# A change to a kernel

A Trainium2 kernel in Tile for eight cores. Each change is traced through the code before it is run; then its result is given, and at the end why.

## The inputs

From the reference program:

~~~python
kernel_name = 'mk_prb_d2_jaxref_r8_2454fa'
~~~

The reference program's inputs, by name, type and shape, before any split over the cores:

~~~text
L0_attn_x: bfloat16 [2, 1024, 128]
L0_attn_Wq: bfloat16 [128, 1024]
L0_attn_bq: bfloat16 [1024]
L0_attn_Wkv: bfloat16 [128, 256]
L0_attn_bkv: bfloat16 [256]
L0_attn_Wo: bfloat16 [1024, 128]
L0_ffn_router_w: bfloat16 [128, 14]
L0_ffn_w1: bfloat16 [14, 128, 256]
L0_ffn_b1: bfloat16 [14, 256]
L0_ffn_w2: bfloat16 [14, 256, 128]
L0_ffn_b2: bfloat16 [14, 128]
L1_attn_W_in: bfloat16 [128, 512]
L1_attn_W_delta: bfloat16 [256, 256]
L1_attn_b_delta: bfloat16 [256]
L1_attn_W_B: bfloat16 [256, 16]
L1_attn_W_C: bfloat16 [256, 16]
L1_attn_A_log: bfloat16 [256, 16]
L1_attn_D_param: bfloat16 [256]
L1_attn_W_out: bfloat16 [256, 128]
L1_ffn_gate_w: bfloat16 [8, 128]
L1_ffn_w1: bfloat16 [8, 512, 128]
L1_ffn_w2: bfloat16 [8, 128, 512]
~~~

## The kernel

This version passes the check below. Parts that the changes do not touch are left out, as marked.

~~~python
import math
import numpy as np
import ml_dtypes
import concourse.bass as bass
from concourse import mybir
F32 = mybir.dt.float32
BF = mybir.dt.bfloat16
ALU = mybir.AluOpType
ACTF = mybir.ActivationFunctionType
AX = mybir.AxisListType
GROUPS = [list(range(8))]
ALL = ("core_a", "core_b", "hbm")
ORDERED = {mybir.EngineType.PE, mybir.EngineType.Activation, mybir.EngineType.DVE, mybir.EngineType.Pool}
LNEXP = "natural_log_exp_and_others"
def input_shard_spec():
    return {
        "L0_attn_x": ("core_a", None, None),
        "L1_attn_W_delta": (None, ("core_b", "hbm")),
        "L1_attn_b_delta": (("core_b", "hbm"),),
        "L1_attn_A_log": (("core_b", "hbm"), None),
        "L1_attn_D_param": (("core_b", "hbm"),),
        "L1_ffn_w1": (ALL, None, None),
        "L1_ffn_w2": (ALL, None, None),
    }
# ... lines 25 to 37 left out
    mis = np.zeros((128, 248), np.float32)
# ... lines 39 to 42 left out
def kernel(tc, ins, outs):
    nc = tc.nc
    T = {k: nc.inline_tensor(v, name="tab_" + k) for k, v in _tables().items()}
    V, S, G, PE = nc.vector, nc.scalar, nc.gpsimd, nc.tensor
    sy = nc.sync
    out = outs[0]
    cbd = nc.dram_tensor("cbd", [8 * 256], BF)
    ohd = nc.dram_tensor("ohd", [14 * 256], BF)
    with tc.manual_schedule(engines=ORDERED), tc.tile_pool(name="w", bufs=1) as wp, tc.tile_pool(name="s", bufs=1) as sp, \
            tc.tile_pool(name="r", bufs=2) as rp, \
            tc.tile_pool(name="ps", bufs=5, space=bass.MemoryType.PSUM) as psp, \
            tc.tile_pool(name="pa", bufs=1, space=bass.MemoryType.PSUM) as pap:
        def ps(shape=(128, 512), dt=F32):
            return psp.tile(list(shape), dt, name="ps", tag="ps")
        j_sy = sy.partition_id() % 4
        b_pe = PE.partition_id() // 4
        j_v = V.partition_id() % 4
        j_g = G.partition_id() % 4
        def table(name):
            tc.keep_in_program_order(S.preload_act_table_set(name))
        table(LNEXP)
        def load(name, shape, src, eng=None):
            t = wp.tile(list(shape), BF, name=name)
# ... lines 66 to 68 left out
        xk = wp.tile([128, 2, 4, 128], BF, name="xk")
# ... lines 70 to 72 left out
        mis = load("mis", (128, 248), T["mis"][:, :], S)
# ... lines 74 to 76 left out
        own = wp.tile([128, 288], BF, name="own")
        sy.dma_start(out=own[:], in_=T["own"][bass.ds(j_sy, 1), :, :])
# ... lines 79 to 85 left out
        dpar = wp.tile([128, 1], BF, name="dpar")
        G.memset(dpar[:], 0.0)
        wout = wp.tile([128, 4, 128], BF, name="wout")
        wno = wp.tile([128, 2, 64], BF, name="wno")
        ident = mis[:, 0:128]
        mask = own[:, 256:288]
        eps = wp.tile([128, 1], F32, name="eps")
        V.memset(eps[:], 1e-5)
        nh = wp.tile([128, 1], F32, name="nh")
        V.memset(nh[:], -0.5)
        junk = wp.tile([128, 512], BF, name="junk")
        V.memset(junk[:], 0.0)
        warm = pap.tile([128, 512], F32, name="warm", tag="yp")
        for _ in range(9):
            PE.matmul(warm[:], lhsT=junk[:, 0:128], rhs=junk[:], start=True, stop=True)
        vv = sp.tile([128, 8, 132], BF, name="vv")
        V.memset(vv[:, :, 128:129], 1.0)
        identf = wp.tile([128, 128], F32, name="identf")
        G.tensor_copy(out=identf[:], in_=ident)
        rwf = sp.tile([128, 14], F32, name="rwf")
        G.tensor_copy(out=rwf[:], in_=rw[:])
        ohT = sp.tile([128, 256], BF, name="ohT")
        G.memset(ohT[:], 0.0)
        xo = sp.tile([128, 2, 128], BF, name="xo")
        for h in range(2):
            G.tensor_copy(out=xo[:, h, :], in_=xk[:, h, bass.ds(j_g, 1), :].rearrange("p o d -> p (o d)"))
        bkf = sp.tile([128, 1], F32, name="bkf")
        G.tensor_copy(out=bkf[:], in_=bk[:])
        bvf = sp.tile([128, 1], F32, name="bvf")
        G.tensor_copy(out=bvf[:], in_=bv[:])
        bqf = sp.tile([128, 8], F32, name="bqf")
        G.tensor_copy(out=bqf[:], in_=bq[:])
        mvk = sp.tile([128, 2, 4, 2], F32, name="mvk")
        rsk = sp.tile([128, 2, 4], F32, name="rsk")
        def ln_stats(xs, mv, nm):
            n = len(xs)
            st = sp.tile([128, n, 6], F32, name="st" + nm)
# ... lines 123 to 126 left out
        def rstd_act(h):
            S.activation(out=rsk[:, h, :], in_=mvk[:, h, :, 1], func=ACTF.Ln, bias=eps[:, 0:1])
            S.activation(out=rsk[:, h, :], in_=rsk[:, h, :], func=ACTF.Exp, scale=-0.5)
        def ln_apply(o, xin, mean, rs, eng=V):
            eng.tensor_scalar(out=o, in0=xin, scalar1=mean, scalar2=rs, op0=ALU.subtract, op1=ALU.mult)
        xnk = sp.tile([128, 2, 4, 128], BF, name="xnk")
        xnT = sp.tile([128, 1024], BF, name="xnT")
        kT = sp.tile([128, 1024], BF, name="kT")
        xno = sp.tile([128, 2, 128], F32, name="xno")
        xnoTf = sp.tile([128, 2, 128], F32, name="xnoTf")
        xnoT = sp.tile([128, 256], BF, name="xnoT")
        def ln_norm(h, eng):
            for g in range(4):
                ln_apply(xnk[:, h, g, :], xk[:, h, g, :], mvk[:, h, g, 0:1], rsk[:, h, g:g + 1], eng)
        def ln_T(h):
            tp = ps((128, 4, 128), BF)
            for g in range(4):
                PE.transpose(tp[:, g, :], xnk[:, h, g, :], ident)
            S.copy(out=xnT[:, h * 512:(h + 1) * 512].rearrange("d (p g) -> d g p", g=4), in_=tp[:])
        def k_mm(h):
            p = ps()
            sl = slice(h * 512, (h + 1) * 512)
            PE.matmul(p[:], lhsT=wkv[:, 0:128], rhs=xnT[:, sl], start=True, stop=False)
            PE.matmul(p[:], lhsT=ident, rhs=peT[:, sl], start=False, stop=True)
            S.activation(out=kT[:, sl], in_=p[:], func=ACTF.Identity, bias=bkf[:, 0:1])
        def v_mm(h):
            p = ps((128, 4, 128))
            for k in range(4):
                kb = 4 * h + k
                PE.matmul(p[:, k, :], lhsT=xnT[:, kb * 128:(kb + 1) * 128], rhs=wkv[:, 128:256], start=True, stop=True)
            S.copy(out=vv[:, 4 * h:4 * h + 4, 0:128], in_=p[:])
        qT = sp.tile([128, 8, 8, 32], BF, name="qT")
        def q_mm(hh, eng):
            p = ps((128, 2, 256))
            for k in range(2):
# ... lines 162 to 173 left out
        scale = 1.0 / math.sqrt(128)
        oT = sp.tile([128, 2, 8, 4, 32], BF, name="oT")
        zall = sp.tile([128, 4, 4], F32, name="zall")
        class Chunk:
# ... lines 178 to 190 left out
            def score(self, n=1):
                c = self.c
                for _ in range(n):
# ... lines 194 to 199 left out
                    pt = rp.tile([128, 512], BF, name="pt", tag="pt", bufs=6)
# ... lines 201 to 205 left out
            def pv(self, n=1):
                if self.oa is None:
                    self.oa = pap.tile([128, 4, 256], F32, name="oa", tag="oa")
                for _ in range(n):
                    kb, pt = self.pend.pop(0)
                    for blk in self.blocks(kb):
                        bank = blk // 2 * 2
                        self.left[bank] -= 1
                        PE.matmul(self.oa[:, blk, 0:129], lhsT=pt[:, blk * 128:(blk + 1) * 128], rhs=vv[:, kb, 0:129],
                                  start=bank not in self.seen, stop=self.left[bank] == 0)
                        self.seen.add(bank)
            def norm(self):
                rz = rp.tile([128, 4, 1], F32, name="rz", tag="rz")
                V.reciprocal(out=rz[:], in_=self.oa[:, :, 128:129])
                self.on = rp.tile([128, 4, 128], BF, name="on", tag="on")
                V.tensor_tensor(out=self.on[:], in0=self.oa[:, :, 0:128], in1=rz[:].to_broadcast([128, 4, 128]),
                                op=ALU.mult)
                V.tensor_copy(out=zall[:, self.c, :], in_=self.oa[:, :, 128])
            def flip(self):
                c = self.c
                p = ps((128, 4, 128), BF)
                for blk in range(4):
                    PE.transpose(p[:, blk, :], self.on[:, blk, :], ident)
                g0 = 2 * (c % 2)
                S.activation(out=oT[:, c // 2, :, g0:g0 + 2, :].rearrange("p h g r -> p g h r"),
                             in_=p[:].rearrange("p b (h r) -> p (b h) r", h=4).rearrange("p (g h) r -> p g h r", g=2),
                             func=ACTF.Identity, bias=bvf[:, 0:1])
        wr = sp.tile([128, 2], F32, name="wr")
        oh = sp.tile([128, 2, 14], F32, name="oh")
        ex = sp.tile([128, 2, 14], F32, name="ex")
        def route():
# ... lines 237 to 239 left out
            mx = sp.tile([128, 2, 1], F32, name="mx")
# ... lines 241 to 243 left out
        def route_w():
            sm = sp.tile([128, 2], F32, name="sm")
            for h in range(2):
                S.activation(out=ex[:, h, :], in_=ex[:, h, :], func=ACTF.Exp, accum_out=sm[:, h:h + 1])
            V.reciprocal(out=wr[:], in_=sm[:])
        def route_T():
            op = ps((14, 2, 128))
            for h in range(2):
                PE.transpose(op[:, h, :], oh[:, h, :], identf[:])
            V.tensor_copy(out=ohT[0:14, :], in_=op[:].rearrange("p a b -> p (a b)"))
            sy.dma_start(out=ohd[:].rearrange("(e t) -> e t", e=14), in_=ohT[0:14, :])
        msk = rp.tile([128, 16, 256], BF, name="msk", tag="dr")[:, 0:14, :]
        xm = rp.tile([128, 16, 256], BF, name="xm", tag="dr")
        def load_msk():
            sy.dma_start(out=msk.rearrange("p e t -> p (e t)"),
                         in_=ohd[:].rearrange("(o f) -> o f", o=1).to_broadcast([128, 14 * 256]))
        hid = []
        def masks(e):
            p = ps((128, 2, 256))
            for k in range(2):
                PE.matmul(p[:, k, :], lhsT=mis[:, e + k:e + k + 1].to_broadcast([128, 128]), rhs=ohT[:],
                          start=True, stop=True)
            V.tensor_tensor(out=xm[:, e:e + 2, :], in0=p[:], in1=xnoT[:].unsqueeze(1).to_broadcast([128, 2, 256]),
                            op=ALU.mult)
        def ffn0_in(e):
            if not hid:
                hid.append(pap.tile([128, 2, 256], F32, name="hid", tag="yp"))
            for k in range(2):
                for c in range(2):
                    PE.matmul(hid[0][:, c, :], lhsT=w10[:, e + k, c::2], rhs=xm[:, e + k, :],
                              start=(e + k + c == 0), stop=False)
            if e == 12:
                for c in range(2):
                    PE.matmul(hid[0][:, c, :], lhsT=b1[:, c::2], rhs=ohT[0:14, :], start=False, stop=c == 1)
        gm = [[sp.tile([128, 14, 128], BF, name=f"gm{c}{h}") for h in range(2)] for c in range(2)]
        gt = sp.tile([128, 2, 256], BF, name="gt")
        def ffn0_act():
            S.activation(out=gt[:], in_=hid[0][:], func=ACTF.Gelu)
        def ffn0_mask(c, h, eng):
            sl = slice(h * 128, (h + 1) * 128)
            eng.tensor_tensor(out=gm[c][h][:], in0=msk[:, :, sl],
                              in1=gt[:, c, sl].unsqueeze(1).to_broadcast([128, 14, 128]), op=ALU.mult)
        x1 = sp.tile([128, 2, 128], F32, name="x1")
        xn1Tf = sp.tile([128, 2, 128], F32, name="xn1Tf")
        xn1T = sp.tile([128, 2, 128], BF, name="xn1T")
        xall = [sp.tile([128, 8, 128], BF, name=f"xall{h}") for h in range(2)]
        xas = {}
        sms = {}
        def x1_moe(h, c):
            if c == 0:
                xas[h] = ps((128, 128))
            p = xas[h]
            for e in range(14):
                PE.matmul(p[:], lhsT=gm[c][h][:, e, :], rhs=w20[:, e, c, :], start=(e == 0 and c == 0), stop=False)
            if c == 1:
                PE.matmul(p[:], lhsT=ohT[0:14, h * 128:(h + 1) * 128], rhs=b2[:], start=False, stop=True)
        def x1_wo(h):
            pw = ps((128, 128))
            for k in range(8):
                PE.matmul(pw[:], lhsT=oT[:, h, k, :, :].rearrange("p g r -> p (g r)"), rhs=wo[:, k, :],
                          start=(k == 0), stop=(k == 7))
            xa = rp.tile([128, 128], F32, name="xa", tag="xa")
            V.tensor_tensor(out=xa[:], in0=pw[:], in1=xo[:, h, :], op=ALU.add)
            sms[h] = xa
        def x1_sum(h):
            V.scalar_tensor_tensor(out=x1[:, h, :], in0=xas[h][:], scalar=wr[:, h:h + 1], in1=sms[h][:],
                                   op0=ALU.mult, op1=ALU.add)
        def x1_norm(h):
            mv = sp.tile([128, 2], F32, name=f"mvx{h}")
            ln_stats([x1[:, h, :]], [mv[:]], f"x{h}")
            rs = sp.tile([128, 1], F32, name=f"rsx{h}")
            V.tensor_scalar(out=rs[:], in0=mv[:, 1:2], scalar1=1e-5, scalar2=None, op0=ALU.add)
            G.tensor_tensor(out=rs[:], in0=rs[:], in1=nh[:], op=ALU.pow)
            xn = rp.tile([128, 128], F32, name="xn1", tag="xn1")
            ln_apply(xn[:], x1[:, h, :], mv[:, 0:1], rs[:, 0:1])
            xas[h] = xn
        def x1_send(h):
            tp = ps((128, 128))
            PE.transpose(tp[:], xas[h][:], identf[:])
            V.tensor_copy(out=xn1T[:, h, :], in_=tp[:])
            with tc.collective(replica_groups=GROUPS, shared_outs=[xall[h][:]], sems=1) as cc:
                (recv,) = cc.sems
                cc.remote_dma_broadcast_einops(xall[h][:], xn1T[:, h, :], remote_sem=recv, repeat="R p f -> S p R f")
                cc.wait_inc(recv, 16, acquire=[xall[h][:]])
            S.copy(out=xn1Tf[:, h, :], in_=tp[:])
        wall = sp.tile([128, 8, 1024], BF, name="wall")
        def send_experts():
            wtp = ps((128, 8, 128), BF)
            for c in range(4):
                PE.transpose(wtp[:, c, :], we1[:, c, :], ident)
            for c in range(4):
                PE.transpose(wtp[:, 4 + c, :], we2[:, c::4], ident)
            wt = sp.tile([128, 1024], BF, name="wt")
            wtpf = wtp[:].rearrange("p a b -> p (a b)")
            S.copy(out=wt[:, 0:512], in_=wtpf[:, 0:512])
            S.copy(out=wt[:, 512:1024], in_=wtpf[:, 512:1024])
            with tc.collective(replica_groups=GROUPS, shared_outs=[wall[:]], sems=1, stream="w") as cc:
                (recv,) = cc.sems
                cc.remote_dma_broadcast_einops(wall[:], wt[:], remote_sem=recv, repeat="R p f -> S p R f")
                cc.wait_inc(recv, 16, acquire=[wall[:]])
        nA = sp.tile([128, 8], F32, name="nA")
        winh = sp.tile([128, 256], BF, name="winh")
        wnoh = sp.tile([128, 2, 64], BF, name="wnoh")
        wbr = sp.tile([128, 2, 8, 16], BF, name="wbr")
        wcr = sp.tile([128, 2, 8, 16], BF, name="wcr")
        dD = sp.tile([128, 64], BF, name="dD")
        sel = sp.tile([128, 64, 16], BF, name="sel")
        self_ = sel[:].rearrange("p d n -> p (d n)")
        def ssm_consts():
            S.activation(out=nA[:], in_=alog[:], func=ACTF.Exp)
            G.tensor_scalar(out=winh[:], in0=win[:], scalar1=0.5, scalar2=None, op0=ALU.mult)
            G.tensor_scalar(out=wnoh[:], in0=wno[:], scalar1=0.5, scalar2=None, op0=ALU.mult)
            G.tensor_copy(out=wbr[:], in_=wb[:].unsqueeze(2).to_broadcast([128, 2, 8, 16]))
            G.tensor_copy(out=wcr[:], in_=wc[:].unsqueeze(2).to_broadcast([128, 2, 8, 16]))
            G.tensor_tensor(out=dD[:], in0=mis[:, 0:64], in1=dpar[:, 0:1].to_broadcast([128, 64]), op=ALU.mult)
            G.tensor_scalar(out=nA[:], in0=nA[:], scalar1=-1.0, scalar2=None, op0=ALU.mult)
        G.tensor_copy(out=sel[:], in_=mis[:, 0:64].unsqueeze(2).to_broadcast([128, 64, 16]))
        dls = [sp.tile([128, 512], BF, name=f"dl{h}") for h in range(2)]
        for h in range(2):
            G.memset(dls[h][:], 0.0)
        st = {}
        def pre_u(h):
            rhs = xall[h][:].rearrange("p (b j) q -> p b q j", b=2)[:, bass.ds(b_pe, 1), :, :].rearrange(
                "p o q j -> p (o q) j")
            uT = rp.tile([128, 2, 512], BF, name="uT", tag="uT")
            uo = rp.tile([128, 512], BF, name="uo", tag="uo")
            if h == 1:
                table("silu_and_others")
            for c in range(3):
# ... lines 373 to 380 left out
                else:
                    th = rp.tile([128, 512], F32, name="th", tag="th", bufs=2)
# ... lines 383 to 386 left out
        def pre_delta(h):
            s = st[h]
            pd = ps()
            for c in range(2):
                PE.matmul(pd[0:64, :], lhsT=wdl[:, c, :], rhs=s["uT"][:, c, :], start=(c == 0), stop=(c == 1))
            e = rp.tile([64, 512], F32, name="spe", tag="spe")
            V.tensor_scalar(out=e[:], in0=pd[0:64, :], scalar1=bdl[:, 0:1], scalar2=40.0, op0=ALU.add, op1=ALU.min)
            S.activation(out=e[:], in_=e[:], func=ACTF.Exp)
            S.activation(out=e[:], in_=e[:], func=ACTF.Ln, bias=1.0)
            s["e"], s["pd"] = e, pd
        def pre_bc(h):
            s = st[h]
            bc = rp.tile([128, 2, 512], BF, name="bc", tag="bc")
            for q, w in enumerate((wbr, wcr)):
                p = ps()
                for c in range(2):
                    PE.matmul(p[:], lhsT=w[:, c, :, :].rearrange("p a b -> p (a b)"), rhs=s["uT"][:, c, :],
                              start=(c == 0), stop=(c == 1))
                S.copy(out=bc[:, q, :], in_=p[:])
            s["bc"] = bc
        def pre_du(h):
            s = st[h]
            dl = dls[h]
            V.scalar_tensor_tensor(out=dl[0:64, :], in0=s["pd"][0:64, :], scalar=bdl[:, 0:1], in1=s["e"][:], op0=ALU.add,
                                   op1=ALU.max)
            du = rp.tile([64, 512], BF, name="du", tag="du")
            V.tensor_tensor(out=du[:], in0=dl[0:64, :], in1=s["uo"][0:64, :], op=ALU.mult)
            dr = rp.tile([128, 8, 512], BF, name="dr", tag="dr")
            s.update(dl=dl, du=du, dr=dr)
            for i in range(2 if h == 0 else 0, 8):
                sy.dma_start(out=dr[:, i, :], in_=du[8 * i:8 * i + 8, :].unsqueeze(1).to_broadcast([8, 16, 512]))
        def pre_d(h):
            yp = pap.tile([128, 512], F32, name="yp", tag="yp")
            PE.matmul(yp[64:128, :], lhsT=dD[:], rhs=st[h]["uo"][:], start=True, stop=False)
            st[h]["yp"] = yp
        def tile_a(h, i):
            s = st[h]
            p = ps()
            PE.matmul(p[:], lhsT=self_[:, i * 128:(i + 1) * 128], rhs=s["dl"][:], start=True, stop=True)
            a = rp.tile([128, 512], F32, name="a", tag="a", bufs=4)
            S.activation(out=a[:], in_=p[:], func=ACTF.Exp, scale=nA[:, i:i + 1])
            if h == 0 and i < 2:
                p = ps()
                PE.matmul(p[:], lhsT=self_[0:64, i * 128:(i + 1) * 128], rhs=s["du"][:], start=True, stop=True)
                S.copy(out=s["dr"][:, i, :], in_=p[:])
            s[i] = a
        def tile_b(h, i):
            s = st[h]
            bb = rp.tile([128, 512], BF, name="bb", tag="bb", bufs=4)
            eng = V if h == 0 and i == 0 else G
            eng.tensor_tensor(out=bb[:], in0=s["dr"][:, i, :], in1=s["bc"][:, 0, :], op=ALU.mult)
            s[i] = (s[i], bb)
        def tile_scan(h, i):
            s = st[h]
            a, bb = s[i]
            hs = rp.tile([128, 512], BF, name="hs", tag="hs", bufs=9)
            V.tensor_tensor_scan(out=hs[:], data0=a[:], data1=bb[:],
                                 initial=0.0 if h == 0 else st[0]["hs"][i][:, 511:512], op0=ALU.mult, op1=ALU.add)
            s["hs"][i] = hs
            hc = rp.tile([128, 512], BF, name="hc", tag="hc", bufs=3)
            V.tensor_tensor(out=hc[:], in0=hs[:], in1=s["bc"][:, 1, :], op=ALU.mult)
            s[i] = hc
        def tile_y(h, i):
            PE.matmul(st[h]["yp"][64:128, :], lhsT=mis[:, 128 + 56 - 8 * i:128 + 120 - 8 * i], rhs=st[h][i][:],
                      start=False, stop=(i == 7))
        yT = [sp.tile([128, 4, 128], BF, name=f"yT{h}") for h in range(2)]
        yall = [sp.tile([128, 8, 512], BF, name=f"yall{h}") for h in range(2)]
        def mamba_out(h):
            s = st[h]
            V.tensor_tensor(out=yT[h][64:128, :, :].rearrange("p j q -> p q j"),
                            in0=s["yp"][64:128, :].rearrange("p (q j) -> p q j", j=4),
                            in1=s["uo"][64:128, :].rearrange("p (q j) -> p q j", j=4), op=ALU.mult)
            with tc.collective(replica_groups=GROUPS, shared_outs=[yall[h][64:128, :, :]], sems=1) as cc:
                (recv,) = cc.sems
                cc.remote_dma_broadcast_einops(yall[h][64:128, :, :], yT[h][64:128, :, :].rearrange("p j q -> p (j q)"),
                                               remote_sem=recv, repeat="R p f -> S p R f")
                cc.wait_inc(recv, 16, acquire=[yall[h][64:128, :, :]])
        cbT = sp.tile([8, 256], BF, name="cbT")
        cbr = sp.tile([128, 8, 256], BF, name="cbr")
        gwf = sp.tile([128, 8], F32, name="gwf")
        gst = {}
        def gate_w():
            gp = ps((128, 8), BF)
            PE.transpose(gp[:], gw[:], mis[0:8, 0:8])
            S.copy(out=gwf[:], in_=gp[:])
        def gate_a(h):
            lp = ps((128, 8))
            PE.matmul(lp[:], lhsT=xn1Tf[:, h, :], rhs=gwf[:], start=True, stop=True)
            lg = rp.tile([128, 8], F32, name="lg", tag="lg")
            S.copy(out=lg[:], in_=lp[:])
            gst[h] = lg
        def gate_b(h):
            lg = gst[h]
            t8 = rp.tile([128, 8], F32, name="t8", tag="t8")
            V.max(out=t8[:], in_=lg[:])
            ge = rp.tile([128, 8], F32, name="ge", tag="ge")
            V.tensor_scalar(out=ge[:], in0=lg[:], scalar1=t8[:, 1:2], scalar2=None, op0=ALU.is_ge)
            V.tensor_scalar(out=lg[:], in0=lg[:], scalar1=t8[:, 0:1], scalar2=None, op0=ALU.subtract)
            S.activation(out=lg[:], in_=lg[:], func=ACTF.Exp)
            gst[h] = (ge, lg)
        def gate_c(h):
            ge, lg = gst[h]
            V.tensor_tensor(out=ge[:], in0=ge[:], in1=lg[:], op=ALU.mult)
            sm = rp.tile([128, 1], F32, name="sm1", tag="sm1")
            V.reduce_sum(out=sm[:], in_=ge[:], axis=AX.X)
            V.reciprocal(out=sm[:], in_=sm[:])
            V.tensor_scalar(out=ge[:], in0=ge[:], scalar1=sm[:, 0:1], scalar2=None, op0=ALU.mult)
        def gate_d(h):
            op = ps((8, 128))
            PE.transpose(op[:], gst[h][0][:], identf[:])
            S.copy(out=cbT[:, h * 128:(h + 1) * 128], in_=op[:])
        xc = sp.tile([128, 8, 256], BF, name="xc")
        def moe_in():
            sy.dma_start(out=cbd[:].rearrange("(e t) -> e t", e=8), in_=cbT[:])
            sy.dma_start(out=cbr[:].rearrange("p e t -> p (e t)"),
                         in_=cbd[:].rearrange("(o f) -> o f", o=1).to_broadcast([128, 2048]))
        def moe_xc():
            V.tensor_tensor(out=xc[:], in0=cbr[:],
                            in1=xn1T[:].rearrange("p h q -> p (h q)").unsqueeze(1).to_broadcast([128, 8, 256]), op=ALU.mult)
        m1 = []
        hts = {}
        def moe_l1(e, half):
            p = ps((128, 2, 256))
            for c in range(2):
                k = half * 2 + c
                PE.matmul(p[:, c, :], lhsT=wall[:, e, k * 128:(k + 1) * 128], rhs=xc[:, e, :], start=True, stop=True)
            ht = rp.tile([128, 2, 256], BF, name="ht", tag="ht", bufs=3)
            S.activation(out=ht[:], in_=p[:], func=ACTF.Relu)
            hts[e, half] = ht
        def moe_l2(e, half):
            if not m1:
                m1.append(pap.tile([128, 2, 128], F32, name="m1", tag="oa"))
            for c in range(2):
                k = half * 2 + c
                for h in range(2):
                    PE.matmul(m1[0][:, h, :], lhsT=hts[e, half][:, c, h * 128:(h + 1) * 128],
                              rhs=wall[:, e, 512 + k * 128:512 + (k + 1) * 128],
                              start=(e == 0 and k == 0 and h == 0), stop=(e == 7 and k == 3 and h == 1))
        base = sp.tile([128, 256], BF, name="base")
        ball = sp.tile([128, 8, 256], BF, name="ball")
        def moe_out():
            V.tensor_tensor(out=base[:], in0=m1[0][:].rearrange("p a b -> p (a b)"),
                            in1=x1[:].rearrange("p a b -> p (a b)"), op=ALU.add)
            with tc.collective(replica_groups=GROUPS, shared_outs=[ball[:]], sems=1, stream="w") as cc:
                (recv,) = cc.sems
                cc.remote_dma_broadcast_einops(ball[:], base[:], remote_sem=recv, repeat="R p f -> S p R f")
                cc.wait_inc(recv, 16, acquire=[ball[:]])
        ov = out[:, :, :].rearrange("b (h q j) d -> b h q j d", h=2, j=4)
        bv4 = ball[:].rearrange("p (b j) (h d) -> p b h j d", b=2, h=2)
        def final(h, b, eng):
            p = ps((128, 4, 128))
            for j in range(4):
                for s in range(4):
                    PE.matmul(p[:, j, :], lhsT=yall[h][64:128, 4 * b + s, j * 128:(j + 1) * 128],
                              rhs=wout[64:128, s, :], start=(s == 0), stop=(s == 3 and eng is V))
                if eng is not V:
                    PE.matmul(p[:, j, :], lhsT=ident, rhs=ball[:, 4 * b + j, h * 128:(h + 1) * 128], start=False,
                              stop=True)
            ot = rp.tile([128, 4, 128], BF, name="ot", tag="ot", bufs=4)
            if eng is V:
                V.tensor_tensor(out=ot[:], in0=p[:], in1=bv4[:, b, h, :, :], op=ALU.add)
            else:
                S.copy(out=ot[:], in_=p[:])
            sy.dma_start(out=ov[b, h, :, :, :], in_=ot[:])
        def fill(n):
            w = pap.tile([128, 512], F32, name="warm", tag="yp")
            for _ in range(n):
                PE.matmul(w[:], lhsT=junk[:, 0:128], rhs=junk[:], start=True, stop=True)
        mvo = sp.tile([128, 2, 2], F32, name="mvo")
        rso = sp.tile([128, 2], F32, name="rso")
# ... lines 557 to 559 left out
        V.tensor_copy(out=mvo[:], in_=mvk[:, :, bass.ds(j_v, 1), :].rearrange("p h o s -> p h (o s)"))
        ln_norm(0, V)
        ln_T(0)
        V.tensor_copy(out=rso[:], in_=rsk[:, :, bass.ds(j_v, 1)].rearrange("p h o -> p (h o)"))
        tpos = []
        for k in range(2):
            ln_apply(xno[:, k, :], xo[:, k, :], mvo[:, k, 0:1], rso[:, k:k + 1])
            tpo = ps((128, 128))
            PE.transpose(tpo[:], xno[:, k, :], identf[:])
            tpos.append(tpo)
        for k in range(2):
            V.tensor_copy(out=xnoTf[:, k, :], in_=tpos[k][:])
            S.copy(out=xnoT[:, (1 - k) * 128:(2 - k) * 128], in_=tpos[1 - k][:])
        ln_norm(1, G)
        route()
        k_mm(0)
# ... lines 576 to 586 left out
        bdl = load("bdl", (64, 1), ins["L1_attn_b_delta"][:].rearrange("(d o) -> d o", o=1))
# ... lines 588 to 590 left out
        sy.dma_start(out=dpar[0:64, :], in_=ins["L1_attn_D_param"][:].rearrange("(d o) -> d o", o=1))
        sy.dma_start(out=wout[64:128, :, :], in_=ins["L1_attn_W_out"][:, :].rearrange("(j k) m -> k j m", j=4))
        gw = load("gw", (8, 128), ins["L1_ffn_gate_w"][:, :])
        c0, c1, c2, c3 = Chunk(0), Chunk(1), Chunk(2), Chunk(3)
# ... lines 595 to 612 left out
        ffn0_in(10)
        c1.score(1)
        c0.pv(2)
        ffn0_in(12)
        c1.score(2)
        c0.norm()
        ln_T(1)
        k_mm(1)
        route_w()
        c1.pv(2)
        c0.flip()
        table("gelu_and_others")
        ffn0_act()
        c1.pv(2)
        v_mm(1)
        c1.norm()
        ffn0_mask(0, 0, V)
        c1.flip()
        table("exp_and_others")
        ffn0_mask(1, 0, V)
        c2.score(2)
        x1_moe(0, 0)
        x1_wo(0)
        c2.score(1)
        x1_moe(0, 1)
        x1_sum(0)
        x1_norm(0)
        c2.pv(1)
        c2.score(1)
        c2.pv(1)
        c2.score(1)
        c2.pv(1)
        c2.score(1)
        x1_send(0)
        ssm_consts()
        ffn0_mask(0, 1, V)
        c3.score(1)
        c2.pv(3)
        c3.score(1)
        c2.norm()
        ffn0_mask(1, 1, V)
        c3.score(2)
        x1_moe(1, 0)
        c2.flip()
        c3.pv(1)
        for _ in range(4):
            c3.score(1)
            c3.pv(1)
        pre_u(0)
        c3.pv(3)
        pre_delta(0)
        c3.norm()
        x1_moe(1, 1)
        pre_bc(0)
        pre_du(0)
        tile_a(0, 0)
        tile_b(0, 0)
        c3.flip()
        tile_a(0, 1)
        tile_b(0, 1)
        pre_d(0)
        tile_scan(0, 0)
        tile_a(0, 2)
        tile_b(0, 2)
        x1_wo(1)
        x1_sum(1)
        x1_norm(1)
        tile_a(0, 3)
        tile_scan(0, 1)
        tile_y(0, 0)
        x1_send(1)
        tile_b(0, 3)
        tile_scan(0, 2)
        send_experts()
        tile_y(0, 1)
        gate_w()
        gate_a(0)
        tile_a(0, 4)
        tile_b(0, 4)
        gate_a(1)
        tile_scan(0, 3)
        gate_b(0)
        gate_b(1)
        tile_y(0, 2)
        tile_a(0, 5)
        tile_b(0, 5)
        tile_scan(0, 4)
        gate_c(0)
        gate_c(1)
        tile_y(0, 3)
        tile_a(0, 6)
        tile_b(0, 6)
        pre_u(1)
        gate_d(0)
        gate_d(1)
        moe_in()
        tile_scan(0, 5)
        tile_y(0, 4)
        pre_delta(1)
        tile_a(0, 7)
        tile_b(0, 7)
        tile_scan(0, 6)
        tile_y(0, 5)
        pre_bc(1)
        pre_du(1)
        moe_xc()
        tile_a(1, 0)
        tile_b(1, 0)
        tile_scan(0, 7)
        tile_y(0, 6)
        tile_a(1, 1)
        tile_b(1, 1)
        mh = [(e, k) for e in range(8) for k in range(2)]
        l2 = []
        def moe_step(n):
            for _ in range(n):
                if mh:
                    moe_l1(*mh[0])
                    l2.append(mh.pop(0))
                if len(l2) > 1 or (l2 and not mh):
                    moe_l2(*l2.pop(0))
        moe_step(2)
        tile_a(1, 2)
        tile_b(1, 2)
        tile_scan(1, 0)
        tile_y(0, 7)
        mamba_out(0)
        pre_d(1)
        for i in range(1, 8):
            moe_step(2)
            if i + 2 < 8:
                tile_a(1, i + 2)
                tile_b(1, i + 2)
            tile_scan(1, i)
            moe_step(1)
            tile_y(1, i - 1)
            if i == 6:
                moe_out()
        tile_y(1, 7)
        mamba_out(1)
        final(0, 0, S)
        final(0, 1, S)
        final(1, 0, V)
        final(1, 1, S)
~~~

## The check

Each version is built for the chip and then run in the instruction-level simulator with its race detector on. The run must end, and the outputs must be finite and agree with the reference within bounds. A version can fail by a data race, a semaphore race, a deadlock, NaN or inf, wrong values, a read of memory that it has not written, or a refusal by the build. The simulator fills memory that was never written with NaN and refuses most reads of bytes that still belong to an earlier tile. Tile gives a tile its slot at its first write; tiles of one tag take their slots in the order in which the code first writes them, while other ready work may be reordered; a deadlock over slots is found when the kernel is built.

## Change 1, to the kernel above

~~~diff
--- before.py
+++ after.py
@@ -46,7 +46,7 @@
     V, S, G, PE = nc.vector, nc.scalar, nc.gpsimd, nc.tensor
     sy = nc.sync
     out = outs[0]
-    cbd = nc.dram_tensor("cbd", [8 * 256], BF)
+    cbd = [nc.dram_tensor(f"cbd{h}", [8 * 128], BF) for h in range(2)]
     ohd = nc.dram_tensor("ohd", [14 * 256], BF)
     with tc.manual_schedule(engines=ORDERED), tc.tile_pool(name="w", bufs=1) as wp, tc.tile_pool(name="s", bufs=1) as sp, \
             tc.tile_pool(name="r", bufs=2) as rp, \
@@ -56,8 +56,6 @@
             return psp.tile(list(shape), dt, name="ps", tag="ps")
         j_sy = sy.partition_id() % 4
         b_pe = PE.partition_id() // 4
-        j_v = V.partition_id() % 4
-        j_g = G.partition_id() % 4
         def table(name):
             tc.keep_in_program_order(S.preload_act_table_set(name))
         table(LNEXP)
@@ -96,8 +94,10 @@
         junk = wp.tile([128, 512], BF, name="junk")
         V.memset(junk[:], 0.0)
         warm = pap.tile([128, 512], F32, name="warm", tag="yp")
-        for _ in range(9):
+        for _ in range(8):
             PE.matmul(warm[:], lhsT=junk[:, 0:128], rhs=junk[:], start=True, stop=True)
+        j_v = V.partition_id() % 4
+        b_v = V.partition_id() // 4
         vv = sp.tile([128, 8, 132], BF, name="vv")
         V.memset(vv[:, :, 128:129], 1.0)
         identf = wp.tile([128, 128], F32, name="identf")
@@ -107,8 +107,6 @@
         ohT = sp.tile([128, 256], BF, name="ohT")
         G.memset(ohT[:], 0.0)
         xo = sp.tile([128, 2, 128], BF, name="xo")
-        for h in range(2):
-            G.tensor_copy(out=xo[:, h, :], in_=xk[:, h, bass.ds(j_g, 1), :].rearrange("p o d -> p (o d)"))
         bkf = sp.tile([128, 1], F32, name="bkf")
         G.tensor_copy(out=bkf[:], in_=bk[:])
         bvf = sp.tile([128, 1], F32, name="bvf")
@@ -252,10 +250,10 @@
                 PE.transpose(op[:, h, :], oh[:, h, :], identf[:])
             V.tensor_copy(out=ohT[0:14, :], in_=op[:].rearrange("p a b -> p (a b)"))
             sy.dma_start(out=ohd[:].rearrange("(e t) -> e t", e=14), in_=ohT[0:14, :])
-        msk = rp.tile([128, 16, 256], BF, name="msk", tag="dr")[:, 0:14, :]
-        xm = rp.tile([128, 16, 256], BF, name="xm", tag="dr")
+        msk = sp.tile([128, 14, 256], BF, name="msk")
+        xm = sp.tile([128, 14, 256], BF, name="xm")
         def load_msk():
-            sy.dma_start(out=msk.rearrange("p e t -> p (e t)"),
+            sy.dma_start(out=msk[:].rearrange("p e t -> p (e t)"),
                          in_=ohd[:].rearrange("(o f) -> o f", o=1).to_broadcast([128, 14 * 256]))
         hid = []
         def masks(e):
@@ -347,7 +345,7 @@
         wbr = sp.tile([128, 2, 8, 16], BF, name="wbr")
         wcr = sp.tile([128, 2, 8, 16], BF, name="wcr")
         dD = sp.tile([128, 64], BF, name="dD")
-        sel = sp.tile([128, 64, 16], BF, name="sel")
+        sel = sp.tile([64, 64, 16], BF, name="sel")
         self_ = sel[:].rearrange("p d n -> p (d n)")
         def ssm_consts():
             S.activation(out=nA[:], in_=alog[:], func=ACTF.Exp)
@@ -357,10 +355,7 @@
             G.tensor_copy(out=wcr[:], in_=wc[:].unsqueeze(2).to_broadcast([128, 2, 8, 16]))
             G.tensor_tensor(out=dD[:], in0=mis[:, 0:64], in1=dpar[:, 0:1].to_broadcast([128, 64]), op=ALU.mult)
             G.tensor_scalar(out=nA[:], in0=nA[:], scalar1=-1.0, scalar2=None, op0=ALU.mult)
-        G.tensor_copy(out=sel[:], in_=mis[:, 0:64].unsqueeze(2).to_broadcast([128, 64, 16]))
-        dls = [sp.tile([128, 512], BF, name=f"dl{h}") for h in range(2)]
-        for h in range(2):
-            G.memset(dls[h][:], 0.0)
+        G.tensor_copy(out=sel[:], in_=mis[0:64, 0:64].unsqueeze(2).to_broadcast([64, 64, 16]))
         st = {}
         def pre_u(h):
             rhs = xall[h][:].rearrange("p (b j) q -> p b q j", b=2)[:, bass.ds(b_pe, 1), :, :].rearrange(
@@ -406,35 +401,43 @@
             s["bc"] = bc
         def pre_du(h):
             s = st[h]
-            dl = dls[h]
-            V.scalar_tensor_tensor(out=dl[0:64, :], in0=s["pd"][0:64, :], scalar=bdl[:, 0:1], in1=s["e"][:], op0=ALU.add,
+            dd = rp.tile([64, 2, 512], BF, name="dd", tag="dd")
+            V.scalar_tensor_tensor(out=dd[:, 0, :], in0=s["pd"][0:64, :], scalar=bdl[:, 0:1], in1=s["e"][:], op0=ALU.add,
                                    op1=ALU.max)
-            du = rp.tile([64, 512], BF, name="du", tag="du")
-            V.tensor_tensor(out=du[:], in0=dl[0:64, :], in1=s["uo"][0:64, :], op=ALU.mult)
-            dr = rp.tile([128, 8, 512], BF, name="dr", tag="dr")
-            s.update(dl=dl, du=du, dr=dr)
-            for i in range(2 if h == 0 else 0, 8):
-                sy.dma_start(out=dr[:, i, :], in_=du[8 * i:8 * i + 8, :].unsqueeze(1).to_broadcast([8, 16, 512]))
+            V.tensor_tensor(out=dd[:, 1, :], in0=dd[:, 0, :], in1=s["uo"][0:64, :], op=ALU.mult)
+            s.update(dd=dd, dr={})
+        def spread(h, i):
+            s = st[h]
+            dr = rp.tile([128, 2, 512], BF, name="dr", tag="drt", bufs=6)
+            s["dr"][i] = dr
+            if h == 0 and i < 2:
+                for k in range(2):
+                    p = ps()
+                    PE.matmul(p[:], lhsT=self_[:, i * 128:(i + 1) * 128], rhs=s["dd"][:, k, :], start=True, stop=True)
+                    if k == 0:
+                        a = rp.tile([128, 512], F32, name="a", tag="a", bufs=4)
+                        S.activation(out=a[:], in_=p[:], func=ACTF.Exp, scale=nA[:, i:i + 1])
+                        s[i] = a
+                    else:
+                        S.copy(out=dr[:, k, :], in_=p[:])
+            else:
+                sy.dma_start(out=dr[:], in_=s["dd"][8 * i:8 * i + 8, :, :].rearrange("d k t -> d (k t)").unsqueeze(
+                    1).to_broadcast([8, 16, 1024]))
         def pre_d(h):
             yp = pap.tile([128, 512], F32, name="yp", tag="yp")
             PE.matmul(yp[64:128, :], lhsT=dD[:], rhs=st[h]["uo"][:], start=True, stop=False)
             st[h]["yp"] = yp
         def tile_a(h, i):
             s = st[h]
-            p = ps()
-            PE.matmul(p[:], lhsT=self_[:, i * 128:(i + 1) * 128], rhs=s["dl"][:], start=True, stop=True)
-            a = rp.tile([128, 512], F32, name="a", tag="a", bufs=4)
-            S.activation(out=a[:], in_=p[:], func=ACTF.Exp, scale=nA[:, i:i + 1])
-            if h == 0 and i < 2:
-                p = ps()
-                PE.matmul(p[:], lhsT=self_[0:64, i * 128:(i + 1) * 128], rhs=s["du"][:], start=True, stop=True)
-                S.copy(out=s["dr"][:, i, :], in_=p[:])
-            s[i] = a
+            if i not in s:
+                a = rp.tile([128, 512], F32, name="a", tag="a", bufs=4)
+                S.activation(out=a[:], in_=s["dr"][i][:, 0, :], func=ACTF.Exp, scale=nA[:, i:i + 1])
+                s[i] = a
         def tile_b(h, i):
             s = st[h]
             bb = rp.tile([128, 512], BF, name="bb", tag="bb", bufs=4)
             eng = V if h == 0 and i == 0 else G
-            eng.tensor_tensor(out=bb[:], in0=s["dr"][:, i, :], in1=s["bc"][:, 0, :], op=ALU.mult)
+            eng.tensor_tensor(out=bb[:], in0=s["dr"][i][:, 1, :], in1=s["bc"][:, 0, :], op=ALU.mult)
             s[i] = (s[i], bb)
         def tile_scan(h, i):
             s = st[h]
@@ -449,20 +452,23 @@
         def tile_y(h, i):
             PE.matmul(st[h]["yp"][64:128, :], lhsT=mis[:, 128 + 56 - 8 * i:128 + 120 - 8 * i], rhs=st[h][i][:],
                       start=False, stop=(i == 7))
-        yT = [sp.tile([128, 4, 128], BF, name=f"yT{h}") for h in range(2)]
-        yall = [sp.tile([128, 8, 512], BF, name=f"yall{h}") for h in range(2)]
+        ys = [sp.tile([128, 8, 128], BF, name=f"ys{h}") for h in range(2)]
+        yr = [sp.tile([128, 8, 128], BF, name=f"yr{h}") for h in range(2)]
+        for h in range(2):
+            G.memset(ys[h][64:128, :, :], 0.0)
         def mamba_out(h):
             s = st[h]
-            V.tensor_tensor(out=yT[h][64:128, :, :].rearrange("p j q -> p q j"),
+            V.tensor_tensor(out=ys[h][64:128, :, :].rearrange("p (b j) q -> p b q j", b=2)[:, bass.ds(b_v, 1), :, :].rearrange(
+                "p o q j -> p (o q) j"),
                             in0=s["yp"][64:128, :].rearrange("p (q j) -> p q j", j=4),
                             in1=s["uo"][64:128, :].rearrange("p (q j) -> p q j", j=4), op=ALU.mult)
-            with tc.collective(replica_groups=GROUPS, shared_outs=[yall[h][64:128, :, :]], sems=1) as cc:
+            with tc.collective(replica_groups=GROUPS, shared_outs=[yr[h][64:128, :, :]], sems=1) as cc:
                 (recv,) = cc.sems
-                cc.remote_dma_broadcast_einops(yall[h][64:128, :, :], yT[h][64:128, :, :].rearrange("p j q -> p (j q)"),
-                                               remote_sem=recv, repeat="R p f -> S p R f")
-                cc.wait_inc(recv, 16, acquire=[yall[h][64:128, :, :]])
-        cbT = sp.tile([8, 256], BF, name="cbT")
-        cbr = sp.tile([128, 8, 256], BF, name="cbr")
+                inc = cc.remote_dma_broadcast_einops(yr[h][64:128, :, :], ys[h][64:128, :, :], remote_sem=recv,
+                                                     rearrange="R P S F -> S P R F")
+                cc.wait_inc(recv, inc, acquire=[yr[h][64:128, :, :]])
+        cbT = [sp.tile([8, 128], BF, name=f"cbT{h}") for h in range(2)]
+        cbr = [sp.tile([128, 8, 128], BF, name=f"cbr{h}") for h in range(2)]
         gwf = sp.tile([128, 8], F32, name="gwf")
         gst = {}
         def gate_w():
@@ -494,60 +500,47 @@
         def gate_d(h):
             op = ps((8, 128))
             PE.transpose(op[:], gst[h][0][:], identf[:])
-            S.copy(out=cbT[:, h * 128:(h + 1) * 128], in_=op[:])
-        xc = sp.tile([128, 8, 256], BF, name="xc")
-        def moe_in():
-            sy.dma_start(out=cbd[:].rearrange("(e t) -> e t", e=8), in_=cbT[:])
-            sy.dma_start(out=cbr[:].rearrange("p e t -> p (e t)"),
-                         in_=cbd[:].rearrange("(o f) -> o f", o=1).to_broadcast([128, 2048]))
-        def moe_xc():
-            V.tensor_tensor(out=xc[:], in0=cbr[:],
-                            in1=xn1T[:].rearrange("p h q -> p (h q)").unsqueeze(1).to_broadcast([128, 8, 256]), op=ALU.mult)
-        m1 = []
+            S.copy(out=cbT[h][:], in_=op[:])
+        xc = [sp.tile([128, 8, 128], BF, name=f"xc{h}") for h in range(2)]
+        def moe_in(h):
+            sy.dma_start(out=cbd[h][:].rearrange("(e t) -> e t", e=8), in_=cbT[h][:])
+            sy.dma_start(out=cbr[h][:].rearrange("p e t -> p (e t)"),
+                         in_=cbd[h][:].rearrange("(o f) -> o f", o=1).to_broadcast([128, 1024]))
+        def moe_xc(h):
+            V.tensor_tensor(out=xc[h][:], in0=cbr[h][:], in1=xn1T[:, h, :].unsqueeze(1).to_broadcast([128, 8, 128]),
+                            op=ALU.mult)
+        m1 = {}
         hts = {}
-        def moe_l1(e, half):
-            p = ps((128, 2, 256))
-            for c in range(2):
-                k = half * 2 + c
-                PE.matmul(p[:, c, :], lhsT=wall[:, e, k * 128:(k + 1) * 128], rhs=xc[:, e, :], start=True, stop=True)
-            ht = rp.tile([128, 2, 256], BF, name="ht", tag="ht", bufs=3)
+        def moe_l1(h, e):
+            p = ps((128, 4, 128))
+            for c in range(4):
+                PE.matmul(p[:, c, :], lhsT=wall[:, e, c * 128:(c + 1) * 128], rhs=xc[h][:, e, :], start=True, stop=True)
+            ht = rp.tile([128, 4, 128], BF, name="ht", tag="ht", bufs=3)
             S.activation(out=ht[:], in_=p[:], func=ACTF.Relu)
-            hts[e, half] = ht
-        def moe_l2(e, half):
+            hts[h, e] = ht
+        def moe_l2(h, e):
             if not m1:
-                m1.append(pap.tile([128, 2, 128], F32, name="m1", tag="oa"))
-            for c in range(2):
-                k = half * 2 + c
-                for h in range(2):
-                    PE.matmul(m1[0][:, h, :], lhsT=hts[e, half][:, c, h * 128:(h + 1) * 128],
-                              rhs=wall[:, e, 512 + k * 128:512 + (k + 1) * 128],
-                              start=(e == 0 and k == 0 and h == 0), stop=(e == 7 and k == 3 and h == 1))
-        base = sp.tile([128, 256], BF, name="base")
-        ball = sp.tile([128, 8, 256], BF, name="ball")
-        def moe_out():
-            V.tensor_tensor(out=base[:], in0=m1[0][:].rearrange("p a b -> p (a b)"),
-                            in1=x1[:].rearrange("p a b -> p (a b)"), op=ALU.add)
-            with tc.collective(replica_groups=GROUPS, shared_outs=[ball[:]], sems=1, stream="w") as cc:
+                m1[0] = pap.tile([128, 2, 512], F32, name="m1", tag="oa")
+            for c in range(4):
+                PE.matmul(m1[0][:, h, 0:128], lhsT=hts[h, e][:, c, :], rhs=wall[:, e, 512 + c * 128:512 + (c + 1) * 128],
+                          start=(e == 0 and c == 0), stop=(e == 7 and c == 3))
+        base = sp.tile([128, 2, 128], F32, name="base")
+        on = sp.tile([128, 2, 128], BF, name="own_out")
+        oall = [sp.tile([128, 8, 128], BF, name=f"oall{h}") for h in range(2)]
+        def moe_out(h):
+            V.tensor_tensor(out=base[:, h, :], in0=m1[0][:, h, 0:128], in1=x1[:, h, :], op=ALU.add)
+        ov = out[:, :, :].rearrange("b (h q j) d -> h q b j d", h=2, j=4)
+        def final(h):
+            p = ps((128, 128))
+            for r in range(8):
+                PE.matmul(p[:], lhsT=yr[h][64:128, r, :], rhs=wout[64:128, r % 4, :], start=(r == 0), stop=(r == 7))
+            V.tensor_tensor(out=on[:, h, :], in0=p[:], in1=base[:, h, :], op=ALU.add)
+            with tc.collective(replica_groups=GROUPS, shared_outs=[oall[h][:]], sems=1, stream="w") as cc:
                 (recv,) = cc.sems
-                cc.remote_dma_broadcast_einops(ball[:], base[:], remote_sem=recv, repeat="R p f -> S p R f")
-                cc.wait_inc(recv, 16, acquire=[ball[:]])
-        ov = out[:, :, :].rearrange("b (h q j) d -> b h q j d", h=2, j=4)
-        bv4 = ball[:].rearrange("p (b j) (h d) -> p b h j d", b=2, h=2)
-        def final(h, b, eng):
-            p = ps((128, 4, 128))
-            for j in range(4):
-                for s in range(4):
-                    PE.matmul(p[:, j, :], lhsT=yall[h][64:128, 4 * b + s, j * 128:(j + 1) * 128],
-                              rhs=wout[64:128, s, :], start=(s == 0), stop=(s == 3 and eng is V))
-                if eng is not V:
-                    PE.matmul(p[:, j, :], lhsT=ident, rhs=ball[:, 4 * b + j, h * 128:(h + 1) * 128], start=False,
-                              stop=True)
-            ot = rp.tile([128, 4, 128], BF, name="ot", tag="ot", bufs=4)
-            if eng is V:
-                V.tensor_tensor(out=ot[:], in0=p[:], in1=bv4[:, b, h, :, :], op=ALU.add)
-            else:
-                S.copy(out=ot[:], in_=p[:])
-            sy.dma_start(out=ov[b, h, :, :, :], in_=ot[:])
+                cc.remote_dma_broadcast_einops(oall[h][:], on[:, h, :], remote_sem=recv, repeat="R p f -> S p R f")
+                cc.wait_inc(recv, 16, acquire=[oall[h][:]])
+            for b in range(2):
+                sy.dma_start(out=ov[h, :, b, :, :], in_=oall[h][:, 4 * b:4 * b + 4, :])
         def fill(n):
             w = pap.tile([128, 512], F32, name="warm", tag="yp")
             for _ in range(n):
@@ -563,15 +556,18 @@
         V.tensor_copy(out=rso[:], in_=rsk[:, :, bass.ds(j_v, 1)].rearrange("p h o -> p (h o)"))
         tpos = []
         for k in range(2):
-            ln_apply(xno[:, k, :], xo[:, k, :], mvo[:, k, 0:1], rso[:, k:k + 1])
+            ln_apply(xno[:, k, :], xk[:, k, bass.ds(j_v, 1), :].rearrange("p o d -> p (o d)"), mvo[:, k, 0:1],
+                     rso[:, k:k + 1])
             tpo = ps((128, 128))
             PE.transpose(tpo[:], xno[:, k, :], identf[:])
             tpos.append(tpo)
         for k in range(2):
             V.tensor_copy(out=xnoTf[:, k, :], in_=tpos[k][:])
-            S.copy(out=xnoT[:, (1 - k) * 128:(2 - k) * 128], in_=tpos[1 - k][:])
+        for k in range(2):
+            S.copy(out=xnoT[:, k * 128:(k + 1) * 128], in_=tpos[k][:])
         ln_norm(1, G)
         route()
+        V.tensor_copy(out=xo[:], in_=xk[:, :, bass.ds(j_v, 1), :].rearrange("p h o d -> p h (o d)"))
         k_mm(0)
         q_mm(0, S)
         route_T()
@@ -612,145 +608,158 @@
         masks(12)
         ffn0_in(10)
         c1.score(1)
-        c0.pv(2)
         ffn0_in(12)
         c1.score(2)
+        c0.pv(2)
         c0.norm()
-        ln_T(1)
-        k_mm(1)
-        route_w()
-        c1.pv(2)
-        c0.flip()
         table("gelu_and_others")
         ffn0_act()
-        c1.pv(2)
-        v_mm(1)
+        c1.pv(4)
+        c0.flip()
         c1.norm()
         ffn0_mask(0, 0, V)
+        ln_T(1)
         c1.flip()
+        ffn0_mask(1, 0, V)
+        k_mm(1)
         table("exp_and_others")
-        ffn0_mask(1, 0, V)
+        route_w()
+        x1_wo(0)
+        x1_moe(0, 0)
         c2.score(2)
-        x1_moe(0, 0)
-        x1_wo(0)
-        c2.score(1)
         x1_moe(0, 1)
         x1_sum(0)
         x1_norm(0)
-        c2.pv(1)
-        c2.score(1)
+        v_mm(1)
+        c2.score(2)
         c2.pv(1)
         c2.score(1)
         c2.pv(1)
         c2.score(1)
         x1_send(0)
-        ssm_consts()
         ffn0_mask(0, 1, V)
-        c3.score(1)
-        c2.pv(3)
-        c3.score(1)
+        c2.pv(4)
+        send_experts()
         c2.norm()
+        gate_w()
+        gate_a(0)
         ffn0_mask(1, 1, V)
         c3.score(2)
+        c2.flip()
+        gate_b(0)
         x1_moe(1, 0)
-        c2.flip()
+        c3.score(1)
         c3.pv(1)
-        for _ in range(4):
-            c3.score(1)
-            c3.pv(1)
+        gate_c(0)
+        c3.score(1)
         pre_u(0)
-        c3.pv(3)
+        gate_d(0)
+        moe_in(0)
+        c3.pv(1)
         pre_delta(0)
+        ssm_consts()
+        c3.score(2)
+        c3.pv(2)
+        pre_bc(0)
+        c3.score(2)
+        c3.pv(2)
+        pre_du(0)
+        for i in range(6):
+            spread(0, i)
+        tile_b(0, 0)
+        tile_b(0, 1)
+        c3.pv(2)
         c3.norm()
+        tile_scan(0, 0)
         x1_moe(1, 1)
-        pre_bc(0)
-        pre_du(0)
-        tile_a(0, 0)
-        tile_b(0, 0)
+        pre_d(0)
         c3.flip()
-        tile_a(0, 1)
-        tile_b(0, 1)
-        pre_d(0)
-        tile_scan(0, 0)
         tile_a(0, 2)
         tile_b(0, 2)
+        tile_scan(0, 1)
         x1_wo(1)
         x1_sum(1)
+        tile_y(0, 0)
+        tile_a(0, 3)
+        tile_b(0, 3)
         x1_norm(1)
-        tile_a(0, 3)
-        tile_scan(0, 1)
-        tile_y(0, 0)
+        tile_scan(0, 2)
+        tile_y(0, 1)
         x1_send(1)
-        tile_b(0, 3)
-        tile_scan(0, 2)
-        send_experts()
-        tile_y(0, 1)
-        gate_w()
-        gate_a(0)
+        moe_xc(0)
+        moe_l1(0, 0)
         tile_a(0, 4)
         tile_b(0, 4)
+        spread(0, 6)
+        spread(0, 7)
         gate_a(1)
         tile_scan(0, 3)
-        gate_b(0)
         gate_b(1)
         tile_y(0, 2)
+        moe_l1(0, 1)
+        moe_l2(0, 0)
         tile_a(0, 5)
         tile_b(0, 5)
         tile_scan(0, 4)
-        gate_c(0)
         gate_c(1)
         tile_y(0, 3)
+        moe_l1(0, 2)
+        moe_l2(0, 1)
         tile_a(0, 6)
         tile_b(0, 6)
+        gate_d(1)
+        moe_in(1)
         pre_u(1)
-        gate_d(0)
-        gate_d(1)
-        moe_in()
         tile_scan(0, 5)
         tile_y(0, 4)
+        moe_l2(0, 2)
         pre_delta(1)
         tile_a(0, 7)
         tile_b(0, 7)
         tile_scan(0, 6)
-        tile_y(0, 5)
         pre_bc(1)
         pre_du(1)
-        moe_xc()
+        for i in range(6):
+            spread(1, i)
+        tile_y(0, 5)
+        moe_l1(0, 3)
+        tile_scan(0, 7)
+        tile_y(0, 6)
+        moe_xc(1)
         tile_a(1, 0)
         tile_b(1, 0)
-        tile_scan(0, 7)
-        tile_y(0, 6)
+        moe_l1(0, 4)
+        moe_l2(0, 3)
         tile_a(1, 1)
         tile_b(1, 1)
-        mh = [(e, k) for e in range(8) for k in range(2)]
-        l2 = []
-        def moe_step(n):
-            for _ in range(n):
-                if mh:
-                    moe_l1(*mh[0])
-                    l2.append(mh.pop(0))
-                if len(l2) > 1 or (l2 and not mh):
-                    moe_l2(*l2.pop(0))
-        moe_step(2)
-        tile_a(1, 2)
-        tile_b(1, 2)
         tile_scan(1, 0)
         tile_y(0, 7)
         mamba_out(0)
         pre_d(1)
+        steps = [(0, 5), (0, 6), (0, 7)] + [(1, e) for e in range(8)]
+        l2 = [(0, 4)]
+        def moe_step():
+            if steps:
+                moe_l1(*steps[0])
+                l2.append(steps.pop(0))
+            if len(l2) > 1 or (l2 and not steps):
+                moe_l2(*l2.pop(0))
         for i in range(1, 8):
-            moe_step(2)
-            if i + 2 < 8:
-                tile_a(1, i + 2)
-                tile_b(1, i + 2)
+            if i == 1:
+                spread(1, 6)
+                spread(1, 7)
+            tile_a(1, i + 1) if i < 7 else None
+            tile_b(1, i + 1) if i < 7 else None
+            moe_step()
             tile_scan(1, i)
-            moe_step(1)
             tile_y(1, i - 1)
-            if i == 6:
-                moe_out()
+            moe_step()
+            if i == 5:
+                moe_out(0)
+                final(0)
+        while l2:
+            moe_step()
+        moe_out(1)
         tile_y(1, 7)
         mamba_out(1)
-        final(0, 0, S)
-        final(0, 1, S)
-        final(1, 0, V)
-        final(1, 1, S)
+        final(1)
~~~

### Trace

1. The hunks, in order.
 - `cbd` becomes two DRAM tensors. `j_g` goes, `j_v` moves down, and `b_v` is new on V.
 - `xo` loses its G copies. `msk` and `xm` leave tag "dr" for pool `s`.
 - `sel` shrinks to 64 partitions. `dls` and its memsets go.
 - `pre_du` writes `dd`. The new `spread` writes `dr` (tag "drt", 6 slots) and, for (0,0) and (0,1), `a`. `tile_a` and `tile_b` read `dr`.
 - `yT`/`yall` become `ys`/`yr`, with a `rearrange` send. `cbT`, `cbr` and `xc` are split by half.
 - `m1` becomes [128, 2, 512] in tag "oa". `base` is F32, `on` and `oall` are new, and `final(h)` sends the result.
 - `xno` reads `xk`, and V copies `xo` after `route()`.
 - The driver is reordered: `send_experts`, gates, `ssm_consts`, `pre_u`, `spread` and the MoE steps.

2. `b_v` and `xo`. `xo` is now written by `V.tensor_copy(out=xo[:], in_=xk[:, :, bass.ds(j_v, 1), :]...)`. Its reader is `x1_wo`, much later. `j_v` is set ahead of both its uses. The `ln_apply` for `xno` takes `xk` with a V register on V. All of it closes by trace order.

3. "drt" with six slots. Could a `spread` need a slot whose last reader comes later?
 - `spread(0,0..5)` fills slots 0 to 5. `spread(0,6)` and `spread(0,7)` need (0,0) and (0,1); `tile_b(0,0)` and `tile_b(0,1)` were issued before.
 - `spread(1,0..5)` needs (0,2) to (0,7), and `tile_b(0,7)` is issued before it.
 - `spread(1,6)` and `spread(1,7)` at i=1 need (1,0) and (1,1), both read already.
 
 No cycle arises.

4. The tags "a", "bb", "hs", "hc".
 - "a" has 4 slots: two from `spread`, then (0,2) and (0,3). (0,4) needs (0,0), read by `tile_scan(0,0)`, which is earlier. At (1,2) the slot is that of (0,6), scanned earlier. "bb" follows the same pattern.
 - "hs" has 9 slots. `tile_scan(1,1)` takes the slot of hs(0,0), whose last reader is `tile_scan(1,0)`.
 - "hc" has 3 slots. `tile_scan(1,0)` needs hc(0,5), and `tile_y(0,5)` is earlier.

5. `spread` operands. For h=0, i<2 the matmul has lhsT `self_` with 64 partitions and rhs `dd[:, k, :]` with 64, so K agrees. The DMA moves 8·16·1024 = 131072 elements into 128·2·512 = 131072. Row d·16+n receives delta row 8i+d, the same order as the old selection. `tile_a` skips nothing wrongly, because only `spread` stores s[0] and s[1] early.

6. Attention counts. c0 has 2 units pending and c1 reaches 4 before `c0.pv(2)`, so "pt" peaks at its 6 slots. c2 scores 2+2+1+1 = 6 and pv is 1+1+4 = 6. c3 scores 2+1+1+2+2 = 8 and pv is 1+1+2+2+2 = 8; its `pend` never runs empty early. `k_mm(1)` precedes `c2.score`, and `v_mm(1)` precedes `c2.pv`. The inside of `score` is left out.

7. MoE. `m1` takes 2·512·4 = 4 KiB, two banks, the size of `oa`; its first write follows `c3.norm()`. The halves sit in separate banks, so by the Trainium skill's PSUM page the second half's `start` cannot clear the first's bits. There are eleven entries in `steps`: at i=1, l1(0,5), l2(0,4), l1(0,6), l2(0,5); at i=2, l2(0,6) and l2(0,7); the last l2(1,7) comes at i=6. `moe_out(0)` at i=5 is therefore after l2(0,7), and `moe_out(1)` is after everything.

8. The exchange. `ys` is zeroed by G on 64:128, then V writes the four blocks of batch `b_v`. Block 4b+j carries tokens q·4+j, which rank 4b+j owns. `final` sums r = 0..7 with `wout[64:128, r % 4, :]`; the other batch's senders contribute zeros. The wait uses the returned `inc`. The output view `h q b j d` matches `oall[h][:, 4b:4b+4, :]`. The inside of the rearranging send is not printed and is not ruled on.

9. Space. `msk` and `xm` add 14 KiB, "drt" 12 and `dd` 4, while "dr" drops 16, `dls` 2 and `du` 2. `yall`, `yT`, `ball` and "ot" shed more than `yr`, `ys`, `oall` and the rest add. Growth is small.

10. The move of `ssm_consts()`. It is the only printed writer of six buffers: `nA`, `winh`, `wnoh`, `wbr`, `wcr` and `dD`. Before, it stood right after `x1_send(0)`, ahead of `pre_u(0)`. Now the order is `pre_u(0)`, `gate_d(0)`, `moe_in(0)`, `c3.pv(1)`, `pre_delta(0)`, `ssm_consts()`. Who reads each?
 - `wbr` and `wcr`: `pre_bc(0)`, after it. Closed.
 - `nA`: `spread(0,0)`, after it. Closed.
 - `dD`: `pre_d(0)`, after it. Closed.
 - `winh` and `wnoh`: no printed line reads them. They are the input weights times 0.5.

11. Where can `winh` and `wnoh` be read? `pre_u` is partly left out. Its printed part loads `silu_and_others` only for h == 1, and otherwise an `else` makes an F32 tile `th`. `win` and `wno` are the projection weights that produce `uT` and `uo` there, and halves of them fit the branch without the Silu table, the one taken for h = 0. No other printed function could consume projection weights for `uT`/`uo`. The diff alters no line inside `pre_u`, and the old order kept the halving ahead of `pre_u(0)`.

12. What follows for `pre_u(0)`. Its PE matmul, traced ahead of the G `tensor_scalar` that writes `winh`, gets no read-after-write edge to it, because dependencies are taken from accesses already traced. The tile has not even had its first write, so it has no slot or holds unwritten bytes. No earlier writer of `winh` or `wnoh` exists: the pool has one buffer each, and no memset names them. This suspicion stays open and leads to a failure on every schedule, short only of seeing the left-out reading line.

13. Remaining places. `send_experts` now precedes the first `moe_l1(0,0)`, and `gate_w` precedes `gate_a(0)`. `xn1Tf` half 0 is written in `x1_send(0)` before `gate_a(0)`. `moe_xc(0)` follows `moe_in(0)`. These close.

14. Weighing. Slots, banks, counts and the exchange all close. The one fault is the read of the halved weights in `pre_u(0)` ahead of `ssm_consts()`, a read before any write that no schedule can mend. It would be met before wrong values could reach an output. The forecast is a refused read of never-written memory; the remaining doubt is the left-out body of `pre_u`.

Verdict before the run: it reads memory that it has not written, or goes out of bounds (chance of passing: 12 in 100).

### Result

The version read memory that it had not written, or went out of bounds.

~~~text
concourse.bass_interp.WorkerFailure: Worker process crashed during simulation: 1 (exit code 1), 2 (exit code 1), 3 (exit code 1), 4 (exit code 1), 5 (exit code 1), 6 (exit code 1), 8 (exit code 1)
Worker 1 raised RuntimeError: Attempt to read data for sbuf tensor winh_209 (id: 61) accessed memory that's uninitialized
(The other workers' errors are in this exception's `raised`, and on stderr.)
~~~

## Trying a fix

Steps 10 to 12 found this fault: `winh_209`, named by Worker 1, is the `winh` that only `ssm_consts()` writes, traced after `pre_u(0)`. `wnoh` shares the slip. Moving the call ahead of `pre_u(0)` mends both; likely the reading lines are in its left-out body.

~~~diff
--- before.py
+++ after.py
@@ -653,4 +653,5 @@
         gate_c(0)
         c3.score(1)
+        ssm_consts()
         pre_u(0)
         gate_d(0)
@@ -658,5 +659,4 @@
         c3.pv(1)
         pre_delta(0)
-        ssm_consts()
         c3.score(2)
         c3.pv(2)
~~~

The writes of `winh` and `wnoh` now precede `pre_u(0)` in the trace, so its matmuls wait for them. `pre_bc(0)`, `spread(0, 0)` and `pre_d(0)` still come later. The call adds no tile and waits only on weights and small tables loaded long before, so slots and space stay as they were. The remaining risk is a fault the first hid: the rearranging send of `ys` or the final collectives. These looked closed, so a pass is likelier. Chance of passing: 77 in 100.

The patched version passed the check.

The pass confirms that the late call was the fault and that the forecast's other risks did not bite; the patched version was not run on a chip. It cures the fault, giving up only the placement of `ssm_consts()` behind `pre_u(0)` to `pre_delta(0)`. "likely the reading lines are in its left-out body" is a marked guess, and the run supports it. Right after `x1_send(0)`, the old place, would also put the writes first.

## Why change 1 failed

Dependencies come from accesses already traced, so a read that precedes its write in the code gets no edge to that write, and the later write is instead ordered behind the read. That rule rests on Tile tracing accesses in code order. Before the change, the call's place straight after `x1_send(0)` protected the halved weights. A chip would be harmed too, by the code: the projection would use whatever SBUF held, and the results would be wrong without the checker's stop (not run).

The trace in hindsight. Steps 10 to 12 decided it. Step 11 rested on left-out lines of `pre_u`. The message does not name the reading instruction, but the patch moves the call over `pre_u(0)`, `gate_d(0)`, `moe_in(0)`, `c3.pv(1)` and `pre_delta(0)`, and no printed line of these reads `winh`; `pre_u` is the one of those functions whose own body has lines left out. Neither run says anything about `wnoh` by itself.

Step 6 stands, although earlier `score` calls are left out. In the new order `c0.pv(2)` pops two entries and the later `c1.pv(4)` pops four with no `c1.score` between them, so at least six entries are pending at `c0.pv(2)`. "pt" has 6 slots, and the patched version keeps that order, so no seventh was needed.

Steps 3, 7 and 8 recount correctly. Step 2's "both its uses" undercounts: four printed statements use `j_v`, all after it is set. Step 9's sum was not completed, and its "Growth is small" is false: the first group adds 10 KiB a partition, while the second sheds 26 and adds 13, so the printed total falls by about 3 KiB. The run reached simulation, so space was found.

To carry over. When a change moves a call that writes buffers, list every buffer it writes and find each one's first reader of those values in the new code order, including readers inside functions the diff leaves alone. The call must come before each of these readers.
